# A change to a kernel

A Trainium2 kernel in raw Bass. Each change is traced through the code before it is run; then its result is given, and at the end why.

## The inputs

From the reference program:

~~~python
kernel_name = 'mk_lm_tower_d1_tok_ids512_r4_940e83'
~~~

The reference program's inputs, by name, type and shape:

~~~text
x: int32 [2, 2048]
L0_tok_embed_table: float32 [8000, 128]
L0_tok_conv_w: float32 [128, 3]
L0_tok_gamma: float32 [128]
L0_tok_beta: float32 [128]
L0_attn_ln1_w: float32 [128]
L0_attn_ln1_b: float32 [128]
L0_attn_in_proj_w: float32 [4, 512, 128]
L0_attn_conv_w: float32 [4, 256, 4]
L0_attn_conv_b: float32 [4, 256]
L0_attn_x_proj_w: float32 [4, 40, 256]
L0_attn_dt_proj_w: float32 [4, 256, 8]
L0_attn_dt_proj_b: float32 [4, 256]
L0_attn_A_log: float32 [4, 256, 16]
L0_attn_D_param: float32 [4, 256]
L0_attn_out_proj_w: float32 [4, 128, 256]
L0_attn_block_norm_w: float32 [4, 128]
L0_attn_norm_f_w: float32 [128]
L0_attn_ln2_w: float32 [128]
L0_attn_ln2_b: float32 [128]
L0_attn_fc1_w: float32 [512, 128]
L0_attn_fc1_b: float32 [512]
L0_attn_fc2_w: float32 [128, 512]
L0_attn_fc2_b: float32 [128]
L0_ffn_Wr: float32 [128, 8]
L0_ffn_br: float32 [8]
L0_ffn_W1: float32 [8, 128, 512]
L0_ffn_b1: float32 [8, 512]
L0_ffn_W2: float32 [8, 512, 128]
L0_ffn_b2: float32 [8, 128]
~~~

## The kernel

This version passes the check below. Parts that the changes do not touch are left out, as marked.

~~~python
from contextlib import ExitStack
import concourse.bass as bass
import numpy as np
from concourse import mybir
F32 = mybir.dt.float32
BF16 = mybir.dt.bfloat16
U32 = mybir.dt.uint32
ALU = mybir.AluOpType
ACT = mybir.ActivationFunctionType
AX = mybir.AxisListType.X
ds = bass.ds
P = 128
TC = 512
BATCH = 2
TOK = 4096
NCH = TOK // TC
CPB = NCH // BATCH
TT = TC // P
NL = 4
HV = 2
NS = 16
KC = 4
KT = 3
R = 8
DI = HV * P
UN = HV * NS
ITEMS = NL * NCH
E = 8
HB = 4
EPS = 1e-5
SMALL = 2.0 ** -12
SQRT_HALF = 0.5 ** 0.5
LOG_EXP = "natural_log_exp_and_others"
VEC = {}
# ... lines 35 to 41 stand in the diff
NVEC = _at
CON = {}
_at = 0
for _name, _n in (("ident", P), ("mean", P), ("center", P), ("pick", 2 * NS), ("keep", ITEMS), ("eps", 1), ("one", 1),
                  ("rank", E)):
# ... lines 47 to 52 stand in the diff
NB = 4
LEAD_B, LEAD_A, LAG = 3, 3, 4
CF = 11
FILLS = {0: [("C", 11), ("C", 12)], 1: [("C", 13)], 2: [("C", 14)], 3: [("C", 15)], 6: [("z", 0)], 7: [("z", 1)],
         10: [("x", 0)], 13: [("x", 1)], 16: [("xd", 0)], 18: [("dt", 0)], 25: [("dt", 1)], 28: [("stat", 0)]}
for _n in range(CF):
# ... lines 59 to 64 left out
FIRST_AT = {use: k for k, use in enumerate(FIRST_USES)}
LAST_AT = {use: k for k, use in enumerate([use for use in BANK_USES if use[0] == "C" and use[1] >= CF])}
def rounds(eng, one_round):
    one_round(0)
    with eng.Fori(1, CPB) as k:
# ... lines 70 to 76 stand in the diff
            return ctx.enter_context(nc.sbuf_tensor(name, shape, dt))
        def sem(name):
            return ctx.enter_context(nc.semaphore(name))
        psum = ctx.enter_context(nc.psum_tensor("banks", [P, 8, TC], F32))
        def bank(b):
# ... lines 82 to 87 stand in the diff
        r = sb("r", [P, NCH, TC])
        ident = Cn[:, CON["ident"]:CON["ident"] + P]
        meanw = Cn[:, CON["mean"]:CON["mean"] + P]
        center = Cn[:, CON["center"]:CON["center"] + P]
        eps = Cn[:, CON["eps"]:CON["eps"] + 1]
        one = Cn[:, CON["one"]:CON["one"] + 1]
        def v(name, k=0):
            return V[:, VEC[name] + k:VEC[name] + k + 1]
        h_ring = sb("h_ring", [P, NS, TC])
        c_all = sb("c_all", [P, NS, TC])
        decay = sb("decay", [P, ND, TC])
        prod = sb("prod", [P, NP, TC])
        delta = sb("delta", [P, 2, HV, TC])
        du = sb("du", [P, 2, HV, TC])
        xs = sb("xs", [P, 2, HV, TC])
        zs = sb("zs", [P, 2, HV, TC])
# ... lines 104 to 118 left out
        lg = sb("lg", [P, HV, TC])
# ... lines 120 to 149 left out
        with nc.Block() as block:
            @block.sync
            def _(sp):
                sp.dma_start(V[:, :], vec).then_inc(loaded, 16)
                sp.dma_start(Cn[:, :], con).then_inc(loaded, 16)
                sp.dma_start(idx[:, :], tok).then_inc(w_in, 16)
                sp.dma_start(wx_all, win_x).then_inc(folded, 16)
                sp.dma_start(cw_all, conv_w.partition_broadcast(P)).then_inc(folded, 16)
                for l in range(NL):
                    sp.wait_ge(w_zero, l + 1)
                    sp.dma_start(wf[:, W_Z:W_Z + DI], win_z[:, l, :]).then_inc(w_out, 16)
                    for h in range(HV):
                        for rep in range(3):
                            sp.dma_start(wf[:, W_X + h * P + 32 * rep:W_X + h * P + 32 * rep + 32],
                                         xproj[l, :, h, R:R + 2 * NS]).then_inc(w_out, 16)
                        sp.dma_start(wf[:, W_X + h * P + 96:W_X + h * P + 96 + R], xproj[l, :, h, 0:R]).then_inc(w_out, 16)
                    sp.dma_start(wf[96:96 + R, W_DT:W_DT + DI], dtw[l, :, :]).then_inc(w_out, 16)
                    sp.wait_ge(w_out, (11 * l + 10) * 16)
                    sp.wait_ge(picked, l + 2)
                    sp.dma_start(w_d[l, :, :], wf[:, :]).then_inc(w_out, 16)
                    sp.wait_ge(w_out, (11 * l + 11) * 16)
                    sp.sem_inc(neg_a, 1)
                def one_round(k):
                    for s in range(2):
                        sp.wait_ge(q0["h0_made"][s], k + 1)
                        sp.dma_start(h0_d[k + s * CPB, :, :], s_h0[s])\
                          .then_inc(q0["h0_kept"][s], 16)
                        sp.wait_ge(q0["scl"][s], 3 * k + 2)
                        sp.dma_start(s_d[k + s * CPB, :, :], s_s[s])\
                          .then_inc(q0["s_kept"][s], 16)
                rounds(sp, one_round)
                for s in range(2):
                    sp.wait_ge(q0["h0_kept"][s], 16 * CPB)
                    sp.wait_ge(q0["s_kept"][s], 16 * CPB)
            @block.gpsimd
            def _(pool):
                pool.memset(hn[:, :], 0.0)
                pool.memset(h_init[:, :, :], 0.0)
                pool.wait_ge(w_in, 16)
                for k in range(CPB):
                    for s in range(2):
                        if k:
                            pool.wait_ge(q0["turned"][s], k)
                        for t in range(TT):
                            col = (k + s * CPB) * TT + t
                            pool.indirect_dma_start(
                                out=g_tok[:, s, t * P:(t + 1) * P], out_offset=None, in_=embed,
                                in_offset=bass.IndirectOffsetOnAxis(ap=idx[:, col:col + 1], axis=0))\
                                .then_inc(gathered[s], 16)
            @block.tensor
            def _(pe):
                pe.wait_ge(loaded, 32)
                def one_round(k):
                    for s in range(2):
                        pe.wait_ge(gathered[s], (k + 1) * 16 * TT)
                        for t in range(TT):
                            last = pe.transpose(bank(4 * s)[:, t * P:(t + 1) * P], g_tok[:, s, t * P:(t + 1) * P], ident)
                        last.then_inc(q0["turned"][s], 1)
                    for m, (src, ready, count) in enumerate(((ta, "tap2", k + 1), (s_h0, "h0_made", k + 1),
                                                             (s_s, "scl", 3 * k + 2)), 1):
                        for s in range(2):
                            pe.wait_ge(q0[ready][s], count)
                            pe.matmul(bank(4 * s + 1), center, src[s], start=True, stop=True)\
                              .then_inc(q0["cen"][s], 1)
                        for s in range(2):
                            pe.wait_ge(q0["sqd"][s], 3 * k + m)
                            pe.matmul(bank(4 * s + 2), meanw, s_sq[s], start=True, stop=True)\
                              .then_inc(q0["var"][s], 1)
                rounds(pe, one_round)
            @block.scalar
            def _(act):
# ... lines 221 to 252 left out
            def _(dve):
# ... lines 254 to 261 left out
                for l in range(NL):
                    if l:
                        dve.wait_ge(neg_a, l)
                    src = wx_all[:, l, :].unsqueeze(1).to_broadcast([P, KC, DI])
# ... lines 266 to 320 left out
        chosen = sem("chosen")
# ... lines 322 to 330 left out
        kept = sem("kept")
# ... lines 332 to 354 left out
        Y, BB = (0, 1), (2, 3, 4, 5)
        with nc.Block() as block:
            @block.sync
            def _(sp):
                def load(j):
                    l = j // NCH
                    if not isinstance(j, int) or j > 0:
                        sp.wait_ge(bank_full, fill(j - 2, ("dt", 1)) + 1)
                    src = w_d[l, :, :]
                    sp.dma_start(wf[:, :], src).then_inc(front_in, 16)
                def load_out(j):
                    l = j // NCH
                    if not isinstance(j, int) or j > 0:
                        sp.wait_ge(o_full, j)
                    src = outw[l, :, :]
                    sp.dma_start(wo[:, :, :].rearrange("p h n -> p (h n)"), src).then_inc(out_in, 16)
                load(0)
                load_out(0)
                load(1)
                with sp.Fori(1, ITEMS - 1) as j:
                    load(j + 1)
                    load_out(j)
                load_out(ITEMS - 1)
            @block.tensor
            def _(pe):
# ... lines 380 to 408 left out
                def project(i):
                    pe.wait_ge(yz_in, 2 * i + 2)
                    pe.wait_ge(out_in, 16 * (i + 1))
                    for h in range(HV):
                        mm = pe.matmul(bank(Y[1]), wo[:, h, :], yz[:, h, :], start=(h == 0), stop=(h == HV - 1))
                    mm.then_inc(o_full, 1)
                def front(i, step):
# ... lines 416 to 428 left out
                    elif what == "x":
# ... lines 430 to 433 left out
                        mm = pe.matmul(shared(i, ("x", h)), wf[:, o:o + P], hn[:, k:k + TC],
# ... lines 435 to 437 left out
                    elif what == "xd":
# ... lines 439 to 441 left out
                        mm = pe.matmul(shared(i, ("xd", 0)), wf[:, W_X + h * P:W_X + h * P + P], par(xs, j, h),
# ... lines 443 to 491 left out
            def _(act):
# ... lines 493 to 508 left out
                def front(i, step):
# ... lines 510 to 525 left out
                    elif what == "silu":
                        for h in range(HV):
                            act.wait_ge(bank_full, fill(i, ("x", h)) + 1)
                            act.activation(par(xs, j, h), shared(i, ("x", h)), ACT.Silu,
                                           bias=col(V, VEC["conv_b"] + l * HV + h)).then_inc(xs_in, 1)
# ... lines 531 to 595 left out
            def _(dve):
# ... lines 597 to 618 left out
                def gate(i, h):
                    dve.wait_ge(prod_used, UN * i + NS * (h + 1))
                    dve.scalar_tensor_tensor(yt[:, :], par(xs, i, h), col(V, VEC["D"] + (i // NCH) * HV + h),
                                             bank(Y[h]), ALU.mult, ALU.add).then_inc(yt_in, 1)
# ... lines 623 to 629 left out
                def front(i, step, h=0):
                    j = i + 1
                    l = j // NCH
                    if step == "hn":
# ... lines 634 to 639 left out
                        dve.scalar_tensor_tensor(hn[:, KC - 1:KC - 1 + TC], chunk(j), col(V, VEC["block_norm"] + l),
                                                 rstd[:, :], ALU.mult, ALU.mult).then_inc(hn_in, 1)
# ... lines 642 to 644 left out
                    elif step == "rest":
                        dve.wait_ge(part_in, 3 * j + 1)
                        dve.tensor_tensor(rest[:, :], xd[0:96, :], par_s(j, 0, 96), ALU.subtract).then_inc(part_in, 1)
# ... lines 648 to 655 left out
                    elif step == "plus":
                        dve.wait_ge(exp_in, HV * j + h + 1)
                        dve.tensor_scalar(w1p[:, h, :], ea[:, h, :], 1.0, None, ALU.add).then_inc(plus_in, 1)
# ... lines 659 to 662 left out
                    elif step == "diff":
                        dve.wait_ge(base_in, HV * j + h + 1)
                        dve.tensor_tensor(lg[:, h, :], lg[:, h, :], w1p[:, h, :], ALU.subtract).then_inc(diff_in, 1)
                    elif step == "choose":
                        dve.wait_ge(diff_in, HV * j + h + 1)
                        dve.scalar_tensor_tensor(lg[:, h, :], ea[:, h, :], SMALL, lg[:, h, :], ALU.is_ge, ALU.mult)\
                           .then_inc(chosen, 1)
                    elif step == "delta":
                        dve.wait_ge(chosen, HV * j + h + 1)
                        dve.tensor_tensor(par(delta, j, h), lg[:, h, :], small_pos[:, h, :], ALU.add)\
                           .then_inc(delta_in, 1)
                    elif step == "du":
                        dve.wait_ge(delta_in, HV * j + h + 1)
                        dve.tensor_tensor(par(du, j, h), par(delta, j, h), par(xs, j, h), ALU.mult).then_inc(du_in, 1)
# ... lines 677 to 715 left out
            def _(pool):
                def weigh(i, u):
# ... lines 718 to 723 left out
                    pool.tensor_tensor(prod[:, u % NP, :], h_ring[:, n, :], c_all[:, n, :], ALU.mult).then_inc(prod_in, 1)
                def front(i, step, h):
# ... lines 726 to 733 left out
                    elif step == "base":
                        pool.wait_ge(err_in, HV * j + h + 1)
                        pool.tensor_tensor(w1p[:, h, :], w1p[:, h, :], small[:, h, :], ALU.add).then_inc(base_in, 1)
# ... lines 737 to 741 left out
                        if not last and u in FRONT:
                            front(i, *FRONT[u])
                for slot in sorted(FRONT):
                    front(-1, *FRONT[slot])
                body(0, False)
# ... lines 747 to 769 stand in the diff
    sqb = [du[:, s, 0, :] for s in range(2)]
    lnb = [du[:, s, 1, :] for s in range(2)]
    rsb = [xs[:, s, 0, :] for s in range(2)]
    tmp = [xs[:, s, 1, :] for s in range(2)]
# ... lines 774 to 789 stand in the diff
    def chunk(k, s):
        return r[:, k + s * CPB, :]
    with nc.Block() as block:
        @block.sync
        def _(sp):
            sp.dma_start(fc1_s, fc1).then_inc(w_loaded, 16)
# ... lines 796 to 822 stand in the diff
                        pe.wait_ge(q[ready][s], k + 1 if count is None else count)
                        f(s)
                each("sqd", lambda s: pe.matmul(bank(4 * s + 2), meanw, sqb[s], start=True, stop=True)
                     .then_inc(q["var"][s], 1), 3 * k + 1)
                each("hsum", lambda s: pe.matmul(bank(4 * s + 1), center, hsum[s], start=True, stop=True)
# ... lines 828 to 830 left out
                for s in range(2):
                    pe.wait_ge(q["xn"][s], k + 1)
                    for b in range(HB):
                        if b >= 2:
                            pe.wait_ge(q["g_in"][s], HB * k + b - 1)
                        pe.matmul(bank(4 * s + (0, 3)[b % 2]), fc1_s[:, b * P:(b + 1) * P], tmp[s], start=True,
                                  stop=True).then_inc(q["mlp1"][s], 1)
                for s in range(2):
                    for b in range(HB):
                        pe.wait_ge(q["g_in"][s], HB * k + b + 1)
                        mm = pe.matmul(bank(4 * s + 2), fc2_s[:, b, :], gel[s][:, b, :], start=(b == 0),
                                       stop=(b == HB - 1))
                    mm.then_inc(q["mlp2"][s], 1)
                each("h1", lambda s: pe.matmul(bank(4 * s + 1), center, h1[s], start=True, stop=True)
                     .then_inc(q["cen"][s], 1))
                each("sqd", lambda s: pe.matmul(bank(4 * s + 2), meanw, sqb[s], start=True, stop=True)
                     .then_inc(q["var"][s], 1), 3 * k + 3)
                for s in range(2):
                    pe.wait_ge(q["scl"][s], 2 * k + 2)
                    for t in range(TT):
                        mm = pe.matmul(bank(4 * s)[:, t * E:(t + 1) * E], xn[s][:, t * P:(t + 1) * P], wr_s,
# ... lines 852 to 899 stand in the diff
            def one_round(k):
                act.preload_act_table_set(LOG_EXP)
                def rs(m, s):
                    act.wait_ge(q["var"][s], 3 * k + m + 1)
                    act.activation(lnb[s], bank(4 * s + 2), ACT.Ln, bias=eps).then_inc(q["logd"][s], 1)
                    act.wait_ge(q["logd"][s], 3 * k + m + 1)
                    act.activation(rsb[s], lnb[s], ACT.Exp, scale=-0.5).then_inc(q["rst"][s], 1)
                def square(m, s):
# ... lines 908 to 915 stand in the diff
                for s in range(2):
                    square(1, s)
                for s in range(2):
                    rs(1, s)
                for s in range(2):
                    act.wait_ge(q["scl"][s], 2 * k + 1)
                    act.activation(tmp[s], xn[s], ACT.Identity, scale=v("ln2_w"), bias=v("ln2_b"))\
                       .then_inc(q["xn"][s], 1)
                for s in range(2):
                    for b in range(HB):
                        act.wait_ge(q["mlp1"][s], HB * k + b + 1)
                        act.activation(gel[s][:, b, :], bank(4 * s + (0, 3)[b % 2]), ACT.Gelu_apprx_tanh,
                                       bias=v("fc1_b", b)).then_inc(q["g_in"][s], 1)
                act.preload_act_table_set(LOG_EXP)
                for s in range(2):
                    square(2, s)
# ... lines 932 to 952 stand in the diff
                        f(s)
                def hidden(s):
                    dve.wait_ge(q["rst"][s], 3 * k + 1)
                    dve.scalar_tensor_tensor(tmp[s], chunk(k, s), v("norm_f"), rsb[s], ALU.mult, ALU.mult)\
                       .then_inc(q["hid"][s], 1)
                def hsums(s):
                    dve.wait_ge(q["hid"][s], k + 1)
                    dve.wait_ge(q["s_in"][s], 16 * (k + 1))
                    dve.tensor_tensor(hsum[s], tmp[s], s_in[s], ALU.add).then_inc(q["hsum"][s], 1)
                def scaled(m, dst):
                    def f(s):
                        dve.wait_ge(q["rst"][s], 3 * k + m + 1)
                        dve.tensor_tensor(dst[s], bank(4 * s + 1), rsb[s], ALU.mult).then_inc(q["scl"][s], 1)
# ... lines 966 to 970 left out
                def h1s(s):
                    dve.wait_ge(q["a1"][s], k + 1)
                    dve.wait_ge(q["h0_in"][s], 16 * (k + 1))
                    dve.tensor_tensor(h1[s], hsum[s], h0_in[s], ALU.add).then_inc(q["h1"][s], 1)
                each(hidden)
                each(hsums)
                each(scaled(1, xn))
# ... lines 978 to 1018 stand in the diff
    a = {k: np.asarray(x) for k, x in inputs.items()}
    def cols(x):
        return x.reshape(-1, P).T
    pre = "L0_attn_"
    vec = np.concatenate([
# ... lines 1024 to 1030 stand in the diff
    con[:, CON["mean"]:CON["mean"] + P] = 1.0 / P
    con[:, CON["center"]:CON["center"] + P] = np.eye(P) - 1.0 / P
    con[:, CON["pick"]:CON["pick"] + 2 * NS] = np.arange(P)[:, None] % (2 * NS) == np.arange(2 * NS)[None, :]
    con[:, CON["keep"]:CON["keep"] + ITEMS] = np.arange(ITEMS)[None, :] % CPB != 0
# ... lines 1035 to 1046 stand in the diff
        "xproj": a[pre + "x_proj_w"].reshape(NL, R + 2 * NS, HV, P).transpose(0, 3, 2, 1),
        "dtw": a[pre + "dt_proj_w"].transpose(0, 2, 1),
        "outw": a[pre + "out_proj_w"].reshape(NL, P, HV, P).transpose(0, 3, 2, 1).reshape(NL, P, HV * P),
        "fc1": a[pre + "fc1_w"].T,
# ... lines 1051 to 1059 stand in the diff
    args = [nc.dram_tensor(k, x.shape, mybir.dt.from_np(x.dtype), kind="ExternalInput").ap() for k, x in arrays.items()]
    args.append(nc.dram_tensor("out_0", (NCH, TT, P, P), F32, kind="ExternalOutput").ap())
    lm_tower(nc, *args)
    res = _run(nc, [arrays], core_ids=[0])
    return res.results[0]["out_0"].reshape(BATCH, TOK // BATCH, P)
~~~

## The check

Each version is built for the chip and then run in the instruction-level simulator with its race detector on. The run must end, and the outputs must be finite and agree with the reference within bounds. A version can fail by a data race, a semaphore race, a deadlock, NaN or inf, wrong values, a read of memory that it has not written, or a refusal by the build. The simulator fills memory that was never written with NaN and refuses most reads of bytes that still belong to an earlier tile. The race detector takes semaphore waits and drains, with what follows from them, as order. Queue order serves between TensorE's matmuls and transposes, except in the row-tile case below; on another engine it does not order a compute instruction's write after an earlier compute instruction's read, whatever the distance. It also counts as data races, when nothing orders them, two engines on one PSUM bank and 32-partition quadrant, reads included; two matmuls from different row tiles of one tiling mode into one bank and quadrant; and two Pool instructions in which different Q7 cores both read or both write the same 16 partitions, the cores being counted from each operand's start partition. A wait on an engine's compute instruction covers its earlier compute instructions. Most reads of SBUF or PSUM bytes last written under another tensor's name are refused, padding included.

## Change 1, to the kernel above

~~~diff
--- before.py
+++ after.py
@@ -35,7 +35,7 @@
 _at = 0
 for _name, _n in (("tok_w", KT), ("tok_gamma", 1), ("tok_beta", 1), ("ln1_w", 1), ("ln1_b", 1), ("norm_f", 1),
                   ("ln2_w", 1), ("ln2_b", 1), ("fc2_b", 1), ("block_norm", NL), ("fc1_b", HB),
-                  ("conv_b", NL * HV), ("dt_b", NL * HV), ("D", NL * HV), ("b1", E * HB),
+                  ("conv_b", NL * HV), ("dt_b", NL * HV), ("D", NL * HV),
                   ("A", NL * HV * NS)):
     VEC[_name] = _at
     _at += _n
@@ -47,6 +47,16 @@
     CON[_name] = _at
     _at += _n
 NCON = _at
+ET = 256
+NT = TOK // ET + E - 1
+RT = TOK // P
+NX = 2 * HB * P + HB + P
+SORT = {}
+_at = 0
+for _name, _n in (("ones", P), ("before", P), ("multiple", TOK // ET), ("number", NT), ("row", 1), ("restart", E * RT)):
+    SORT[_name] = _at
+    _at += _n
+NSORT = _at
 W_TAP, W_Z, W_X, W_DT = 0, KC * DI, KC * DI + DI, KC * DI + 2 * DI
 NW = W_DT + DI
 ND, NP = 4, 8
@@ -70,7 +80,7 @@
         one_round(k)
 def later(k):
     return not isinstance(k, int) or k > 0
-def lm_tower(nc, tok, embed, vec, con, win_x, win_z, conv_w, xproj, dtw, outw, fc1, fc2, wr, br, w1, w2, b2, out):
+def lm_tower(nc, tok, embed, vec, con, sort, win_x, win_z, conv_w, xproj, dtw, outw, fc1, fc2, wr, br, wexp, out):
     ctx = ExitStack()
     with ctx:
         def sb(name, shape, dt=F32):
@@ -82,6 +92,8 @@
             return psum[:, b, :]
         h0_d = nc.dram_tensor("h0_scratch", [NCH, P, TC], F32, kind="Internal").ap()
         s_d = nc.dram_tensor("s_scratch", [NCH, P, TC], F32, kind="Internal").ap()
+        x_d = nc.dram_tensor("sorted_scratch", [NT * ET, P], F32, kind="Internal").ap()
+        y_d = nc.dram_tensor("results_scratch", [NT * ET, P], F32, kind="Internal").ap()
         w_d = nc.dram_tensor("front_scratch", [NL, P, NW], F32, kind="Internal").ap()
         V = sb("V", [P, NVEC])
         Cn = sb("Cn", [P, NCON])
@@ -747,23 +759,22 @@
                 with pool.Fori(1, ITEMS - 1) as i:
                     body(i, False)
                 body(ITEMS - 1, True)
-        tail(nc, ctx, sem, bank, v, V, Cn, r, ident, meanw, center, eps, h0_d, s_d, fc1, fc2, wr, br, w1, w2, b2, out,
+        tail(nc, ctx, sem, bank, v, V, Cn, r, ident, meanw, center, eps, h0_d, s_d, x_d, y_d, sort, fc1, fc2, wr, br, wexp, out,
              h_ring, c_all, decay, prod, delta, du, xs, zs, sb)
-def tail(nc, ctx, sem, bank, v, V, Cn, r, ident, meanw, center, eps, h0_d, s_d, fc1, fc2, wr, br, w1, w2, b2, out,
+def tail(nc, ctx, sem, bank, v, V, Cn, r, ident, meanw, center, eps, h0_d, s_d, x_d, y_d, sort, fc1, fc2, wr, br, wexp, out,
          h_ring, c_all, decay, prod, delta, du, xs, zs, sb):
     names = ["s_in", "h0_in", "sqd", "var", "rst", "logd", "cen", "scl", "hid", "hsum", "mlp1", "g_in", "mlp2", "a1", "h1",
-             "xn", "out_kept", "rt", "lgt", "mx", "eq", "rk", "rm", "oh", "oht", "ohs", "b2f", "acc0", "th1",
-             "res", "up", "rl", "dn", "wt", "ac"]
+             "xn", "rt", "route", "turned", "flat"]
     q = {n: [sem(f"t_{n}_s{s}") for s in range(2)] for n in names}
     w_loaded = sem("t_w_loaded")
-    flat = c_all[:, :, :].rearrange("p a b -> p (a b)")
-    w1_s = flat[:, 0:E * HB * P].rearrange("p (e n) -> p e n", e=E)
-    w2_s = flat[:, E * HB * P:2 * E * HB * P].rearrange("p (e k o) -> p e k o", e=E, k=HB)
+    zero_in = sem("zero_in")
+    zeroed = sem("zeroed")
     fc1_s = decay[:, 0, :]
     fc2_s = decay[:, 1, :].rearrange("p (k o) -> p k o", k=HB)
     wr_s = decay[:, 2, 0:E]
     br_s = decay[:, 2, E:2 * E]
-    b2_s = decay[0:E, 3, 0:P]
+    zero = decay[:, 3, 0:P]
+    So = prod[:, 2:4, :].rearrange("p a b -> p (a b)")[:, 0:NSORT]
     D = [delta[:, s, :, :] for s in range(2)]
     s_in = [D[s][:, 0, :] for s in range(2)]
     h0_in = [D[s][:, 1, :] for s in range(2)]
@@ -774,16 +785,15 @@
     hsum = [zs[:, s, 0, :] for s in range(2)]
     xn = [zs[:, s, 1, :] for s in range(2)]
     gel = [h_ring[:, 4 * s:4 * s + 4, :] for s in range(2)]
-    hid = [h_ring[:, 8 + 4 * s:12 + 4 * s, :] for s in range(2)]
     h1 = [prod[:, s, :] for s in range(2)]
-    acc = [prod[:, 2 + s, :] for s in range(2)]
-    route = sb("route", [P, 2, 6, TT, E])
-    top = sb("top", [P, 2, 2, TT])
-    oht = sb("oht", [E, 2, TC])
+    xn_tok = c_all[:, 0:NCH, :]
+    h1_tok = c_all[:, NCH:2 * NCH, :]
+    route = sb("route", [P, 2, 3, TT, E])
+    top = sb("top", [P, 2, NCH, TT])
+    one_hot = sb("one_hot", [P, NCH, TT * E])
     lg = [route[:, s, 0] for s in range(2)]
     eq = [route[:, s, 1] for s in range(2)]
     rk = [route[:, s, 2] for s in range(2)]
-    oh = [route[:, s, 3] for s in range(2)]
     rank = Cn[:, CON["rank"]:CON["rank"] + E].unsqueeze(1).to_broadcast([P, TT, E])
     def chunk_d(t, k, s):
         return t[k + s * CPB, :, :]
@@ -796,27 +806,22 @@
             sp.dma_start(fc2_s, fc2).then_inc(w_loaded, 16)
             sp.dma_start(wr_s, wr).then_inc(w_loaded, 16)
             sp.dma_start(br_s, br.partition_broadcast(P)).then_inc(w_loaded, 16)
-            sp.dma_start(b2_s, b2).then_inc(w_loaded, 16)
-            sp.dma_start(w1_s, w1).then_inc(w_loaded, 16)
-            sp.dma_start(w2_s, w2).then_inc(w_loaded, 16)
+            sp.dma_start(So, sort).then_inc(w_loaded, 16)
+            sp.wait_ge(zero_in, 1)
+            sp.dma_start(x_d.rearrange("(p n) c -> p n c", p=P), zero.unsqueeze(1).to_broadcast([P, NT * ET // P, P]))\
+              .then_inc(zeroed, 16)
             def one_round(k):
                 for s in range(2):
                     if later(k):
                         sp.wait_ge(q["a1"][s], k)
-                    if later(k):
                         sp.wait_ge(q["h1"][s], k)
                     sp.dma_start(s_in[s], chunk_d(s_d, k, s)).then_inc(q["s_in"][s], 16)
                     sp.dma_start(h0_in[s], chunk_d(h0_d, k, s)).then_inc(q["h0_in"][s], 16)
-                for s in range(2):
-                    sp.wait_ge(q["res"][s], k + 1)
-                    sp.dma_start(out[k + s * CPB, :, :, :].rearrange("t p c -> p t c"),
-                                 acc[s].rearrange("p (t c) -> p t c", t=TT)).then_inc(q["out_kept"][s], 16)
             rounds(sp, one_round)
-            for s in range(2):
-                sp.wait_ge(q["out_kept"][s], 16 * CPB)
+            sp.wait_ge(zeroed, 16)
         @block.tensor
         def _(pe):
-            pe.wait_ge(w_loaded, 7 * 16)
+            pe.wait_ge(w_loaded, 5 * 16)
             def one_round(k):
                 def each(ready, f, count=None):
                     for s in range(2):
@@ -852,48 +857,10 @@
                                        start=True, stop=True)
                     mm.then_inc(q["rt"][s], 1)
                 for s in range(2):
-                    pe.wait_ge(q["oh"][s], k + 1)
-                    for t in range(TT):
-                        mm = pe.transpose(bank(4 * s + 1)[0:E, t * P:(t + 1) * P], oh[s][:, t, :], ident)
-                    mm.then_inc(q["oht"][s], 1)
-                for s in range(2):
-                    pe.wait_ge(q["ohs"][s], k + 1)
-                    for t in range(TT):
-                        mm = pe.matmul(bank(4 * s + 2)[:, t * P:(t + 1) * P], oht[:, s, t * P:(t + 1) * P], b2_s,
-                                       start=True, stop=True)
-                    mm.then_inc(q["b2f"][s], 1)
-                for s in range(2):
-                    pe.wait_ge(q["ohs"][s], k + 1)
-                    for t in range(TT):
-                        mm = pe.transpose(bank(4 * s + 1)[:, t * P:(t + 1) * P], h1[s][:, t * P:(t + 1) * P], ident)
-                    mm.then_inc(q["th1"][s], 1)
-                def up(s, e, b):
-                    n = e * HB + b
-                    if n >= 2:
-                        pe.wait_ge(q["rl"][s], E * HB * k + n - 1)
-                    pe.matmul(bank(4 * s + (0, 3)[n % 2]), w1_s[:, e, b * P:(b + 1) * P], xn[s], start=True,
-                              stop=True).then_inc(q["up"][s], 1)
-                def down(s, e):
-                    pe.wait_ge(q["rl"][s], E * HB * k + HB * (e + 1))
-                    if e == 0:
-                        pe.wait_ge(q["acc0"][s], k + 1)
-                    else:
-                        pe.wait_ge(q["wt"][s], E * k + e)
-                    for t in range(TT):
-                        for b in range(HB):
-                            mm = pe.matmul(bank(4 * s + 2)[:, t * P:(t + 1) * P], hid[s][:, b, t * P:(t + 1) * P],
-                                           w2_s[:, e, b, :], start=(b == 0), stop=(b == HB - 1))
-                    mm.then_inc(q["dn"][s], 1)
-                for e in range(E + 1):
-                    for s in range(2):
-                        if s == 0 and e < E:
-                            for b in range(HB):
-                                up(0, e, b)
-                        if s == 1 and e < E:
-                            for b in range(HB):
-                                up(1, e, b)
-                        if e < E:
-                            down(s, e)
+                    for src, b in ((h1, 1), (xn, 3)):
+                        for t in range(TT):
+                            mm = pe.transpose(bank(4 * s + b)[:, t * P:(t + 1) * P], src[s][:, t * P:(t + 1) * P], ident)
+                        mm.then_inc(q["turned"][s], 1)
             rounds(pe, one_round)
         @block.scalar
         def _(act):
@@ -908,8 +875,6 @@
                     act.wait_ge(q["cen"][s], 2 * k + m)
                     act.activation(sqb[s], bank(4 * s + 1), ACT.Square).then_inc(q["sqd"][s], 1)
                 for s in range(2):
-                    if later(k):
-                        act.wait_ge(q["res"][s], k)
                     act.activation(sqb[s], chunk(k, s), ACT.Square).then_inc(q["sqd"][s], 1)
                 for s in range(2):
                     rs(0, s)
@@ -932,21 +897,15 @@
                 for s in range(2):
                     rs(2, s)
                 for s in range(2):
-                    act.wait_ge(q["oht"][s], k + 1)
-                    act.activation(oht[:, s, :], bank(4 * s + 1)[0:E, :], ACT.Copy).then_inc(q["ohs"][s], 1)
-                for e in range(E):
-                    for s in range(2):
-                        for b in range(HB):
-                            n = e * HB + b
-                            act.wait_ge(q["up"][s], E * HB * k + n + 1)
-                            if b == 0 and e > 0:
-                                act.wait_ge(q["dn"][s], E * k + e)
-                            act.activation(hid[s][:, b, :], bank(4 * s + (0, 3)[n % 2]), ACT.Relu,
-                                           bias=v("b1", n)).then_inc(q["rl"][s], 1)
+                    for m, dst in enumerate((h1_tok, xn_tok)):
+                        act.wait_ge(q["turned"][s], 2 * k + m + 1)
+                        act.activation(dst[:, k + s * CPB, :], bank(4 * s + (1, 3)[m]), ACT.Identity)\
+                           .then_inc(q["flat"][s], 1)
             rounds(act, one_round)
         @block.vector
         def _(dve):
-            dve.wait_ge(w_loaded, 7 * 16)
+            dve.memset(zero, 0.0).then_inc(zero_in, 1)
+            dve.wait_ge(w_loaded, 5 * 16)
             def one_round(k):
                 def each(f):
                     for s in range(2):
@@ -978,41 +937,271 @@
                 each(a1)
                 each(h1s)
                 each(scaled(2, xn))
+                c = [k + s * CPB for s in range(2)]
                 for s in range(2):
                     dve.wait_ge(q["rt"][s], k + 1)
                     dve.tensor_tensor(lg[s], bank(4 * s)[:, 0:TT * E].rearrange("p (t e) -> p t e", t=TT),
-                                      br_s.unsqueeze(1).to_broadcast([P, TT, E]), ALU.add).then_inc(q["lgt"][s], 1)
-                    dve.wait_ge(q["lgt"][s], k + 1)
-                    dve.reduce_max(top[:, s, 0, :], lg[s], AX).then_inc(q["mx"][s], 1)
-                    dve.wait_ge(q["mx"][s], k + 1)
-                    dve.tensor_tensor(eq[s], lg[s], top[:, s, 0, :].unsqueeze(2).to_broadcast([P, TT, E]),
-                                      ALU.is_equal).then_inc(q["eq"][s], 1)
-                    dve.wait_ge(q["eq"][s], k + 1)
-                    dve.tensor_tensor(rk[s], eq[s], rank, ALU.mult).then_inc(q["rk"][s], 1)
-                    dve.wait_ge(q["rk"][s], k + 1)
-                    dve.reduce_max(top[:, s, 1, :], rk[s], AX).then_inc(q["rm"][s], 1)
-                    dve.wait_ge(q["rm"][s], k + 1)
-                    dve.tensor_tensor(oh[s], rk[s], top[:, s, 1, :].unsqueeze(2).to_broadcast([P, TT, E]),
-                                      ALU.is_equal).then_inc(q["oh"][s], 1)
-                for s in range(2):
-                    dve.wait_ge(q["b2f"][s], k + 1)
-                    if later(k):
-                        dve.wait_ge(q["out_kept"][s], 16 * k)
-                    dve.tensor_copy(acc[s], bank(4 * s + 2)).then_inc(q["acc0"][s], 1)
-                for e in range(E):
-                    for s in range(2):
-                        dve.wait_ge(q["dn"][s], E * k + e + 1)
-                        dve.tensor_tensor(tmp[s].rearrange("p (t c) -> p t c", t=TT),
-                                          bank(4 * s + 2).rearrange("p (t c) -> p t c", t=TT),
-                                          oh[s][:, :, e:e + 1].to_broadcast([P, TT, P]), ALU.mult)\
-                           .then_inc(q["wt"][s], 1)
-                        dve.wait_ge(q["wt"][s], E * k + e + 1)
-                        dve.tensor_tensor(acc[s], acc[s], tmp[s], ALU.add).then_inc(q["ac"][s], 1)
-                        dve.wait_ge(q["ac"][s], E * k + e + 1)
-                for s in range(2):
-                    dve.wait_ge(q["th1"][s], k + 1)
-                    dve.tensor_tensor(acc[s], acc[s], bank(4 * s + 1), ALU.add).then_inc(q["res"][s], 1)
+                                      br_s.unsqueeze(1).to_broadcast([P, TT, E]), ALU.add).then_inc(q["route"][s], 1)
+                for s in range(2):
+                    dve.wait_ge(q["route"][s], 6 * k + 1)
+                    dve.reduce_max(top[:, 0, c[s], :], lg[s], AX).then_inc(q["route"][s], 1)
+                for s in range(2):
+                    dve.wait_ge(q["route"][s], 6 * k + 2)
+                    dve.tensor_tensor(eq[s], lg[s], top[:, 0, c[s], :].unsqueeze(2).to_broadcast([P, TT, E]),
+                                      ALU.is_equal).then_inc(q["route"][s], 1)
+                for s in range(2):
+                    dve.wait_ge(q["route"][s], 6 * k + 3)
+                    dve.tensor_tensor(rk[s], eq[s], rank, ALU.mult).then_inc(q["route"][s], 1)
+                for s in range(2):
+                    dve.wait_ge(q["route"][s], 6 * k + 4)
+                    dve.reduce_max(top[:, 1, c[s], :], rk[s], AX).then_inc(q["route"][s], 1)
+                for s in range(2):
+                    dve.wait_ge(q["route"][s], 6 * k + 5)
+                    dve.tensor_tensor(one_hot[:, c[s], :].rearrange("p (t e) -> p t e", e=E), rk[s],
+                                      top[:, 1, c[s], :].unsqueeze(2).to_broadcast([P, TT, E]),
+                                      ALU.is_equal).then_inc(q["route"][s], 1)
             rounds(dve, one_round)
+    experts(nc, sem, sb, bank, So, ident, x_d, y_d, wexp, out, h_ring, xn_tok, h1_tok, prod, delta, du, xs, zs, top, one_hot)
+def experts(nc, sem, sb, bank, So, ident, x_d, y_d, wexp, out, h_ring, xn_tok, h1_tok, prod, delta, du, xs, zs, top, one_hot):
+    ones = So[:, SORT["ones"]:SORT["ones"] + P]
+    before = So[:, SORT["before"]:SORT["before"] + P]
+    multiple = So[:, SORT["multiple"]:SORT["multiple"] + TOK // ET]
+    number = So[:, SORT["number"]:SORT["number"] + NT]
+    row = So[:, SORT["row"]:SORT["row"] + 1]
+    restart = So[:, SORT["restart"]:SORT["restart"] + E * RT]
+    counts = prod[:, 4:6, :].rearrange("p a b -> p (a b)")[:, 0:4 * RT * E].rearrange("p (a n) -> p a n", a=4)
+    few = prod[:, 6, 0:3 * E].rearrange("p (a e) -> p a e", a=3)
+    cmp_k = prod[:, 6, 128:128 + E * (TOK // ET)].rearrange("p (e n) -> p e n", e=E)
+    cmp_t = prod[:, 6, 256:256 + NT * E].rearrange("p (t e) -> p t e", e=E)
+    tile_e = prod[:, 7, 0:3 * NT].rearrange("p (a t) -> p a t", a=3)
+    slot_f = prod[:, 7, 128:128 + RT]
+    slot = sb("slot", [P, RT], U32)
+    w_row = sb("w_row", [P, NT], U32)
+    gate = prod[:, 7, 256:256 + 4 * RT].rearrange("p (a t) -> p a t", a=4)
+    def te(t):
+        return t.rearrange("p (t e) -> p t e", e=E)
+    hr = h_ring[:, :, :].rearrange("p a b -> p (a b)")
+    w_ring = [hr[:, i * NX:(i + 1) * NX] for i in range(4)]
+    x_ring = [xs[:, i // 2, i % 2, 0:ET].rearrange("p (t c) -> p t c", c=P) for i in range(4)]
+    x_t = [zs[:, i, 0, 0:ET] for i in range(2)]
+    y_s = [zs[:, i, 1, 0:ET].rearrange("p (t c) -> p t c", c=P) for i in range(2)]
+    hid = [t[:, :, :, :].rearrange("p a b c -> p (a b c)")[:, 0:HB * ET].rearrange("p (b c) -> p b c", b=HB)
+           for t in (delta, du)]
+    back = xn_tok
+    sums = sem("sums")
+    counted = sem("counted")
+    zero_diff = sem("zero_diff")
+    gate_exp = sem("gate_exp")
+    gate_in = sem("gate_in")
+    slots_in = sem("slots_in")
+    rows_in = sem("rows_in")
+    scattered = sem("scattered")
+    fetched = [sem(f"fetched{i}") for i in range(4)]
+    x_in = [sem(f"e_x_in{i}") for i in range(4)]
+    turned = sem("e_turned")
+    x_ready = sem("e_x_ready")
+    up = sem("e_up")
+    relu_in = sem("e_relu")
+    down = sem("e_down")
+    y_made = sem("e_y_made")
+    y_kept = [sem(f"e_y_kept{i}") for i in range(2)]
+    taken = [sem(f"taken{c}") for c in range(NCH)]
+    mixed = sem("mixed")
+    kept = sem("out_kept")
+    def tile_rounds(eng, step):
+        for i in range(4):
+            step(0, i)
+        with eng.Fori(1, NT // 4) as k:
+            for i in range(4):
+                step(k, i)
+        for i in range(NT % 4):
+            step(NT // 4, i)
+    def tiles(t_d):
+        return t_d.rearrange("(j t p) c -> j p t c", p=P, t=ET // P)
+    def fixed(j):
+        return isinstance(j, int)
+    with nc.Block() as block:
+        @block.gpsimd
+        def _(pool):
+            def fetch(j):
+                if j >= 4:
+                    pool.wait_ge(y_made, j - 3)
+                pool.indirect_dma_start(out=w_ring[j % 4], out_offset=None, in_=wexp,
+                                        in_offset=bass.IndirectOffsetOnAxis(ap=w_row[:, j:j + 1], axis=0))\
+                    .then_inc(fetched[j % 4], 16)
+            pool.wait_ge(slots_in, 1)
+            for t in range(RT):
+                pool.indirect_dma_start(out=x_d, out_offset=bass.IndirectOffsetOnAxis(ap=slot[:, t:t + 1], axis=0),
+                                        in_=xn_tok[:, t // TT, (t % TT) * P:(t % TT + 1) * P], in_offset=None)\
+                    .then_inc(scattered, 16)
+                if t == RT // 2:
+                    pool.wait_ge(rows_in, 1)
+                    for j in range(4):
+                        fetch(j)
+            for j in range(4, NT):
+                fetch(j)
+            pool.wait_ge(scattered, 16 * RT)
+            pool.wait_ge(y_kept[0], 16 * ((NT + 1) // 2))
+            pool.wait_ge(y_kept[1], 16 * (NT // 2))
+            for t in range(RT):
+                pool.indirect_dma_start(out=back[:, t // TT, (t % TT) * P:(t % TT + 1) * P], out_offset=None, in_=y_d,
+                                        in_offset=bass.IndirectOffsetOnAxis(ap=slot[:, t:t + 1], axis=0))\
+                    .then_inc(taken[t // TT], 16)
+        @block.sync
+        def _(sp):
+            def load(k, i):
+                j = 4 * k + i
+                sp.dma_start(x_ring[i % 4], tiles(x_d)[j, :, :, :]).then_inc(x_in[i % 4], 16)
+            def store(k, i):
+                j = 4 * k + i
+                sp.wait_ge(y_made, j + 1)
+                sp.dma_start(tiles(y_d)[j, :, :, :], y_s[i % 2])\
+                  .then_inc(y_kept[i % 2], 16)
+            sp.wait_ge(scattered, 16 * RT)
+            for j in range(3):
+                load(0, j)
+            def step(k, i):
+                j = 4 * k + i
+                if not fixed(j) or j + 3 < NT:
+                    if not fixed(j) or j > 0:
+                        sp.wait_ge(turned, j)
+                    load(k, i + 3)
+                if not fixed(j) or j > 0:
+                    store(k, i - 1)
+            tile_rounds(sp, step)
+            store(NT // 4, NT % 4 - 1)
+            for c in range(NCH):
+                sp.wait_ge(mixed, TT * (c + 1))
+                sp.dma_start(out[c, :, :, :].rearrange("t p c -> p t c"),
+                             back[:, c, :].rearrange("p (t c) -> p t c", t=TT)).then_inc(kept, 16)
+            sp.wait_ge(kept, 16 * NCH)
+        @block.tensor
+        def _(pe):
+            hot = one_hot[:, :, :].rearrange("p a b -> p (a b)")
+            pe.matmul(bank(0)[:, 0:RT * E], before, hot, start=True, stop=True)
+            pe.matmul(bank(1)[:, 0:RT * E], ones, hot, start=True, stop=True).then_inc(counted, 1)
+            def turn(k, i):
+                j = 4 * k + i
+                pe.wait_ge(x_in[i % 4], 16 * (k + i // 4 + 1))
+                if not fixed(j) or j >= 2:
+                    pe.wait_ge(x_ready, j - 1)
+                for t in range(ET // P):
+                    mm = pe.transpose(bank(i % 2)[:, t * P:(t + 1) * P], x_ring[i % 4][:, t, :], ident)
+                mm.then_inc(turned, 1)
+            def ups(k, i):
+                j = 4 * k + i
+                pe.wait_ge(fetched[i % 4], 16 * (k + i // 4 + 1))
+                pe.wait_ge(x_ready, j + 1)
+                if not fixed(j) or j >= 2:
+                    pe.wait_ge(relu_in, HB * (j - 1))
+                for b in range(HB):
+                    o = 2 + 2 * (i % 2) + b // 2
+                    pe.matmul(bank(o)[:, b % 2 * ET:(b % 2 + 1) * ET], w_ring[i % 4][:, b * P:(b + 1) * P], x_t[i % 2],
+                              start=True, stop=True).then_inc(up, 1)
+            def downs(k, i):
+                j = 4 * k + i
+                pe.wait_ge(relu_in, HB * (j + 1))
+                if not fixed(j) or j >= 2:
+                    pe.wait_ge(y_made, j - 1)
+                for t in range(ET // P):
+                    for b in range(HB):
+                        o = HB * P + b * P
+                        mm = pe.matmul(bank(6 + i % 2)[:, t * P:(t + 1) * P], hid[i % 2][:, b, t * P:(t + 1) * P],
+                                       w_ring[i % 4][:, o:o + P], start=(b == 0), stop=(b == HB - 1))
+                mm.then_inc(down, 1)
+            pe.wait_ge(sums, 9)
+            turn(0, 0)
+            def step(k, i):
+                j = 4 * k + i
+                if not fixed(j) or j + 1 < NT:
+                    turn(k, i + 1)
+                ups(k, i)
+                if not fixed(j) or j > 0:
+                    downs(k, i - 1)
+            tile_rounds(pe, step)
+            downs(NT // 4, NT % 4 - 1)
+        @block.scalar
+        def _(act):
+            act.wait_ge(zero_diff, 1)
+            act.activation(gate[:, 1, :], gate[:, 0, :], ACT.Exp).then_inc(gate_exp, 1)
+            def step(k, i):
+                j = 4 * k + i
+                for b in range(HB):
+                    act.wait_ge(up, HB * j + b + 1)
+                    if b == 0 and (not fixed(j) or j >= 2):
+                        act.wait_ge(down, j - 1)
+                    o = 2 + 2 * (i % 2) + b // 2
+                    act.activation(hid[i % 2][:, b, :], bank(o)[:, b % 2 * ET:(b % 2 + 1) * ET], ACT.Relu,
+                                   bias=w_ring[i % 4][:, 2 * HB * P + b:2 * HB * P + b + 1]).then_inc(relu_in, 1)
+            tile_rounds(act, step)
+        @block.vector
+        def _(dve):
+            done = 0
+            def chain(op):
+                nonlocal done
+                op.then_inc(sums, 1)
+                done += 1
+                dve.wait_ge(sums, done)
+            dve.wait_ge(counted, 1)
+            chain(dve.tensor_copy(counts[:, 0, :].rearrange("p (e t) -> p e t", e=E),
+                                  bank(1)[:, 0:RT * E].rearrange("p (t e) -> p e t", e=E)))
+            chain(dve.tensor_tensor_scan(counts[:, 1, :], restart, counts[:, 0, :], 0.0, ALU.mult, ALU.add))
+            total = counts[:, 1, :].rearrange("p (e t) -> p e t", e=E)
+            chain(dve.tensor_tensor(cmp_k[:, :, :], total[:, :, RT - 1:RT].to_broadcast([P, E, TOK // ET]),
+                                    multiple.unsqueeze(1).to_broadcast([P, E, TOK // ET]), ALU.is_gt))
+            chain(dve.reduce_sum(few[:, 0, :], cmp_k[:, :, :], AX))
+            chain(dve.tensor_tensor_scan(few[:, 1, :], ones[:, 0:E], few[:, 0, :], 0.0, ALU.mult, ALU.add))
+            chain(dve.tensor_tensor(few[:, 2, :], few[:, 1, :], few[:, 0, :], ALU.subtract))
+            chain(dve.scalar_tensor_tensor(te(counts[:, 2, :]), few[:, 2, :].unsqueeze(1).to_broadcast([P, RT, E]),
+                                           float(ET), total.rearrange("p e t -> p t e"), ALU.mult, ALU.add))
+            chain(dve.tensor_tensor(te(counts[:, 2, :]), te(counts[:, 2, :]),
+                                    counts[:, 0, :].rearrange("p (e t) -> p t e", e=E), ALU.subtract))
+            chain(dve.tensor_tensor(counts[:, 3, :], bank(0)[:, 0:RT * E], counts[:, 2, :], ALU.add))
+            chain(dve.tensor_tensor(counts[:, 3, :], counts[:, 3, :], one_hot[:, :, :].rearrange("p a b -> p (a b)"),
+                                    ALU.mult))
+            chain(dve.reduce_sum(slot_f[:, :], te(counts[:, 3, :]), AX))
+            dve.tensor_copy(slot[:, :], slot_f[:, :]).then_inc(slots_in, 1)
+            chain(dve.tensor_tensor(cmp_t[:, :, :], number.unsqueeze(2).to_broadcast([P, NT, E]),
+                                    few[:, 1, :].unsqueeze(1).to_broadcast([P, NT, E]), ALU.is_ge))
+            chain(dve.reduce_sum(tile_e[:, 0, :], cmp_t[:, :, :], AX))
+            chain(dve.tensor_scalar(tile_e[:, 1, :], tile_e[:, 0, :], float(E - 1), float(P), ALU.min, ALU.mult))
+            chain(dve.tensor_scalar(tile_e[:, 2, :], tile_e[:, 1, :], row, None, ALU.add))
+            dve.tensor_copy(w_row[:, :], tile_e[:, 2, :]).then_inc(rows_in, 1)
+            chosen = top[:, 0, :, :].rearrange("p a b -> p (a b)")
+            dve.tensor_tensor(gate[:, 0, :], chosen, chosen, ALU.subtract).then_inc(zero_diff, 1)
+            dve.wait_ge(gate_exp, 1)
+            chain(dve.reciprocal(gate[:, 2, :], gate[:, 1, :]))
+            dve.tensor_tensor(gate[:, 3, :], gate[:, 1, :], gate[:, 2, :], ALU.mult).then_inc(gate_in, 1)
+            def rows(k, i):
+                j = 4 * k + i
+                dve.wait_ge(turned, j + 1)
+                if not fixed(j) or j >= 2:
+                    dve.wait_ge(up, HB * (j - 1))
+                dve.tensor_copy(x_t[i % 2], bank(i % 2)[:, 0:ET]).then_inc(x_ready, 1)
+            def result(k, i):
+                j = 4 * k + i
+                dve.wait_ge(down, j + 1)
+                if not fixed(j) or j >= 2:
+                    dve.wait_ge(y_kept[i % 2], 16 * (2 * k + i // 2))
+                b2 = w_ring[i % 4][:, 2 * HB * P + HB:2 * HB * P + HB + P].unsqueeze(1).to_broadcast([P, ET // P, P])
+                dve.tensor_tensor(y_s[i % 2], bank(6 + i % 2)[:, 0:ET].rearrange("p (t c) -> p t c", c=P), b2, ALU.add)\
+                   .then_inc(y_made, 1)
+            rows(0, 0)
+            def step(k, i):
+                j = 4 * k + i
+                if not fixed(j) or j + 1 < NT:
+                    rows(k, i + 1)
+                if not fixed(j) or j > 0:
+                    result(k, i - 1)
+            tile_rounds(dve, step)
+            result(NT // 4, NT % 4 - 1)
+            dve.wait_ge(gate_in, 1)
+            for t in range(RT):
+                c, o = t // TT, (t % TT) * P
+                if t % TT == 0:
+                    dve.wait_ge(taken[c], 16 * TT)
+                dve.scalar_tensor_tensor(back[:, c, o:o + P], back[:, c, o:o + P], gate[:, 3, t:t + 1],
+                                         h1_tok[:, c, o:o + P], ALU.mult, ALU.add).then_inc(mixed, 1)
 def kernel(**inputs):
     import concourse.bacc as _bacc
     from concourse.bass_utils import run_bass_kernel_spmd as _run
@@ -1024,7 +1213,7 @@
         a["L0_tok_conv_w"], cols(a["L0_tok_gamma"]), cols(a["L0_tok_beta"]), cols(a[pre + "ln1_w"]),
         cols(a[pre + "ln1_b"]), cols(a[pre + "norm_f_w"]), cols(a[pre + "ln2_w"]), cols(a[pre + "ln2_b"]),
         cols(a[pre + "fc2_b"]), cols(a[pre + "block_norm_w"]), cols(a[pre + "fc1_b"]), cols(a[pre + "conv_b"]),
-        cols(a[pre + "dt_proj_b"]), cols(a[pre + "D_param"]), cols(a["L0_ffn_b1"]),
+        cols(a[pre + "dt_proj_b"]), cols(a[pre + "D_param"]),
         a[pre + "A_log"].reshape(NL, HV, P, NS).transpose(2, 0, 1, 3).reshape(P, NL * HV * NS)], axis=1)
     con = np.zeros((P, NCON), np.float32)
     con[:, CON["ident"]:CON["ident"] + P] = np.eye(P)
@@ -1035,12 +1224,20 @@
     con[:, CON["eps"]] = EPS
     con[:, CON["one"]] = 1.0
     con[:, CON["rank"]:CON["rank"] + E] = E - np.arange(E)[None, :]
+    sort = np.zeros((P, NSORT), np.float32)
+    sort[:, SORT["ones"]:SORT["ones"] + P] = 1.0
+    sort[:, SORT["before"]:SORT["before"] + P] = np.arange(P)[:, None] < np.arange(P)[None, :]
+    sort[:, SORT["multiple"]:SORT["multiple"] + TOK // ET] = ET * np.arange(TOK // ET)[None, :]
+    sort[:, SORT["number"]:SORT["number"] + NT] = np.arange(NT)[None, :]
+    sort[:, SORT["row"]] = np.arange(P)
+    sort[:, SORT["restart"]:SORT["restart"] + E * RT] = np.arange(E * RT)[None, :] % RT != 0
     win = a[pre + "in_proj_w"].transpose(2, 0, 1)
     arrays = {
         "tok": a["x"].reshape(TOK // P, P).T.view(np.uint32) if a["x"].dtype == np.int32 else a["x"].reshape(TOK // P, P).T,
         "embed": a["L0_tok_embed_table"],
         "vec": vec,
         "con": con,
+        "sort": sort,
         "win_x": win[:, :, 0:DI],
         "win_z": win[:, :, DI:2 * DI],
         "conv_w": a[pre + "conv_w"].transpose(0, 2, 1),
@@ -1051,9 +1248,10 @@
         "fc2": a[pre + "fc2_w"].reshape(P, HB, P).transpose(2, 1, 0),
         "wr": a["L0_ffn_Wr"],
         "br": a["L0_ffn_br"],
-        "w1": a["L0_ffn_W1"].transpose(1, 0, 2),
-        "w2": a["L0_ffn_W2"].reshape(E, HB, P, P).transpose(2, 0, 1, 3),
-        "b2": a["L0_ffn_b2"],
+        "wexp": np.concatenate([
+            a["L0_ffn_W1"], a["L0_ffn_W2"].reshape(E, HB, P, P).transpose(0, 2, 1, 3).reshape(E, P, HB * P),
+            a["L0_ffn_b1"].reshape(E, HB, P).transpose(0, 2, 1),
+            np.broadcast_to(a["L0_ffn_b2"][:, None, :], (E, P, P))], axis=2).reshape(E * P, NX),
     }
     arrays = {f"in_{k}": np.ascontiguousarray(x) for k, x in arrays.items()}
     nc = _bacc.Bacc("TRN2", target_bir_lowering=False, num_devices=1)
~~~

### Trace

1. The diff in order.
 - VEC loses "b1". New constants: ET=256, NT=4096/256+7=23, RT=32, NX=1024+4+128=1156, NSORT=128+128+16+23+1+256=552.
 - DRAM scratch `x_d` and `y_d` of 5888 rows is added, and `sort` and `wexp` replace w1, w2, b2.
 - `tail`: `zero` in decay slot 3, `So` in prod slots 2-3, `xn_tok`/`h1_tok` in c_all, new `route`, `top`, `one_hot`. The dense expert loop goes; `route`, `turned`, `flat` and `zeroed` arrive.
 - Tail sync, PE, ACT and DVE: `w_loaded` is now 5*16, the `res` and `out_kept` waits go, and transposes enter banks 4s+1 and 4s+3.
 - `experts`: a new block that sorts tokens, scatters, runs 23 tiles through banks 0-7, gathers and stores.
 - Host: packing of `sort` and `wexp`.

2. Space inside reused buffers. `So` takes 552 of 1024 columns. `counts` takes 4*256=1024, exactly prod slots 4-5. In slot 6, `few` is 0-23, `cmp_k` 128-255, `cmp_t` 256-439. In slot 7, `tile_e` is 0-68, `slot_f` 128-159, `gate` 256-383. `w_ring` takes 4*1156=4624 of 8192. Nothing overlaps. Dedicated SBUF shrinks: `oht` frees 1024 columns and `route` 192, against 256 for `one_hot` and about 100 for the rest.

3. Does `w_loaded` reach 80? fc1, fc2, wr, br and `So` are five DMAs of 16, so PE and DVE see it exactly. `zero` is written by a DVE memset, and sync waits `zero_in` 1 before the DMA into `x_d`; 128*46 rows cover 5888. Sync waits `zeroed` 16 before the block ends.

4. ACT no longer waits `res` before the next round. Can rs(0) of round k+1 overwrite `rsb` while DVE scaled(2) of round k reads it? ACT waits `turned` 2k+2. PE makes that after `pe.wait_ge(q["scl"][s], 2 * k + 2)`, and scaled(2) is what increments `scl`. Ordered. The same path orders `h1` and `xn`, which the transposes read before DVE rewrites them: DVE's `hidden` waits `rst` 3k+1, behind ACT's flat copies.

5. Tail banks. The h1 transpose enters 4s+1 after scaled(2), its last DVE reader; square(2) on ACT precedes through `sqd`. The xn transpose enters 4s+3 after `g_in` HB*k+4. Logits in 4s are read by DVE before the next scaled(1), which precedes the next mlp1 through `xn`. All closed by those counts.

6. The DVE routing chain gives six increments of `route` per round with waits 6k+1 to 6k+5. Is `rk` rewritten before the one-hot compare of the last round is done? The rewrite follows a wait for 6(k+1)+3=6k+9, which needs that compare's increment, 6k+6. Closed.

7. Sorting arithmetic. `before` gives an exclusive count over partitions in bank 0, `ones` the totals in bank 1. The scan restarts at every 32nd column. 4096 tokens over 8 experts need at most 23 tiles of 256, so slots stay below 5888. Chain operation 9 is the last read of bank 0, and PE's `pe.wait_ge(sums, 9)` precedes `turn(0, 0)`. `w_row` is min(expert,7)*128+row, below 1024. The gate is exp(0)*1/exp(0)=1. Values are sound.

8. Pool and sync. Fetch j waits `y_made` j-3, that is result(j-4), the last reader of `w_ring[j%4]`. All 32 scatters are issued before fetch(4) blocks. Load j+3 waits `turned` j, freeing x slot (j-1)%4. At k=4, i=3 the load is tile 22; at k=5 none are issued. `y_kept` ends at 12*16 and 11*16, matching the Pool waits. `taken[c]` reaches 64 before DVE uses that chunk. Does anything circle? turn(j+1) needs rows(j-1); ups(j) needs rows(j) and relu(j-2); downs(j-1) needs relu(j-1) and result(j-3); result(j-1) needs downs(j-1). Each dependency is made earlier in the step order, and no cycle appears.

9. Tile banks. Transposes use 0 and 1 with one increment after both halves, and DVE reads after `turned`. Rewriting waits `x_ready` j-1. Downs use 6 and 7, with one increment after the last matmul, and rewriting waits `y_made` j-1. These are whole-bank handovers.

10. Are the ups handed over by whole bank as well? The PE lines are `o = 2 + 2 * (i % 2) + b // 2` and `pe.matmul(bank(o)[:, b % 2 * ET:(b % 2 + 1) * ET], ...).then_inc(up, 1)`. For tile 0: b=0 writes bank 2 columns 0-255, b=1 bank 2 columns 256-511, b=2 and b=3 the halves of bank 3. Each matmul increments `up` separately, and no wait lies between them.

11. ACT runs `act.wait_ge(up, HB * j + b + 1)`. For tile 0, b=0 it waits `up` 1, then reads bank 2 columns 0-255 with Relu. At `up`=1 the b=1 matmul need not be finished, and PE issues it into bank 2 with no wait on `relu_in`. Could another wait order the pair? The only `relu_in` wait in `ups` is HB*(j-1), about tile j-2; `downs` waits come after all four ups. ACT's `down` j-1 wait concerns `hid` of tile j-2. Neither orders ACT's read for b=0 against PE's write for b=1.

12. The columns differ, yet the bank and all four quadrants are the same. The Trainium skill's PSUM page states that a TensorE write and a ScalarE read on one bank and quadrant collide even at disjoint columns. The check counts such an unordered pair as a data race. The pair repeats for b=2/b=3 in bank 3, and in banks 4 and 5 for odd tiles. A middle tile, j=9, has ACT waiting `up` 37 while PE writes the second half of bank 4 for count 38: the same gap.

13. Remaining places: `mixed` counts TT*(c+1) match the per-token-tile increments, and `kept` 16*8 ends the program. The `wexp` columns 0-511, 512-1023, 1024-1027 and 1028-1155 match the slices used. `counts` plus bank 0 has one PSUM input, legal on VectorE.

14. Weighing: arithmetic, slots and waits elsewhere hold. The one fault is the half-bank handover between PE's up matmuls and ACT's Relu, unordered on every tile from the first. The forecast is a data race in the form of a PSUM bank conflict, met before any wrong value is judged.

Verdict before the run: it fails with a data race (chance of passing: 5 in 100).

### Result

The version failed with a data race.

~~~text
PsumBankConflict: PSUM bank conflict (core 0): Activation READ(banks) and the earlier PE WRITE(banks) both use PSUM bank 2, partitions 0-31, and nothing orders them: the earlier instruction is PE instruction #3393 and engine Activation is only synchronized with PE instructions through #3392.
Prior Instruction I-4994 :  PE Matmult out=[dt.float32@banks_set+1280:[[4096, 128], [1, 256]]] in=[dt.float32@zs_set:[[2048, 128], [1, 256]], dt.float32@h_ring_set+128:[[8192, 128], [1, 128]]] start_tensor_calc=True stop_tensor_calc=True tile_size=(128, 128) tile_position=(0, 0)  update:S[e_up]++1
Current Instruction I-5254 : ACT Activation wait:S[e_up]>=1 out=[dt.float32@delta_set:[[2048, 128], [1, 256]]] in=[dt.float32@banks_set+1024:[[4096, 128], [1, 256]], dt.float32@h_ring_set+1024:[[8192, 128], [1, 1]], 1, 0] func=ActivationFunctionType.Relu  update:S[e_relu]++1
~~~

## Trying a fix

Steps 10 to 12 found this. The message's Activation waits `e_up` >= 1 and reads bank 2 at +1024; PE instruction #3393 writes its other half at +1280. A repair can make each Relu wait until both up matmuls of its bank are counted, for all tiles.

~~~diff
--- before.py
+++ after.py
@@ -1128,5 +1128,5 @@
                 j = 4 * k + i
                 for b in range(HB):
-                    act.wait_ge(up, HB * j + b + 1)
+                    act.wait_ge(up, HB * j + 2 * (b // 2) + 2)
                     if b == 0 and (not fixed(j) or j >= 2):
                         act.wait_ge(down, j - 1)
~~~

Relu b=0 and b=1 now wait for count HB*j+2, b=2 and b=3 for HB*j+4, so both halves of a bank are written before ACT reads either. Rewriting by tile j+2 already waits `relu_in` HB*(j+1). PE issues all four ups without waiting between them, so no cycle arises, and no count total changes. The remaining risk is a second fault in later tiles, the scatters or the gathers, which this one hid. Chance of passing: 88 in 100.

The patched version passed the check.

The run confirms that having both halves counted before the first Relu read of each bank closes the race, and no second fault showed in later tiles, the scatters or the gathers; the patched version was not run on a chip. The patch cures the fault. It gives up only the overlap of one half's read with the other half's write, which is the conflict itself. No other printed place needs the same change.

## Why change 1 failed

The rule that decides the case is the Trainium skill's, in its PSUM page: TensorE and ScalarE may not access one bank and quadrant at once, disjoint columns included.

Before the change, each expert `up` matmul filled a whole bank, `bank(4 * s + (0, 3)[n % 2])`, and from the third of a round on (`if n >= 2:`) waited for the Relu that had read the bank last, so a count per matmul was a count per bank.

A chip can be harmed: by the same page an overlap raises `PSUM_COLLISION` and colliding reads mostly return wrong data. Whether the two overlap on a chip here was not run.

The trace in hindsight. Steps 10 to 12 decided it. Step 12's recount for tile 9, a wait for 37 against the write counted as 38, holds and shows that the loop's tiles have the gap too.

The counts of step 8 hold. In step 6 the wait before the next round's `rk` multiply is indeed 6(k+1)+3=6k+9, so that step is sound.

The patched version settles the doubts of steps 4, 6, 8 and 9 for the simulator only.

To carry over. When several matmuls fill parts of one PSUM bank and another engine drains it, check that each drain is ordered against every matmul into that bank and quadrant, not just the one that wrote its columns: either the drain waits for the matmul, as in the patch, or the matmul waits for the drain.
